# A change to a kernel

A Trainium2 kernel in raw Bass. Each change is traced through the code before it is run; then its result is given, and at the end why.

## The inputs

The reference program's inputs, by name, type and shape:

~~~text
x: float32 [3125, 128]
src: int32 [100000]
dst: int32 [100000]
edge_attr_32: float32 [100000, 32]
edge_type_8: int32 [100000]
edge_weight: float32 [100000]
L0_gnn_weight: float32 [128, 128]
L0_gnn_bias: float32 [128]
L0_gnn_bn_gamma: float32 [128]
L0_gnn_bn_beta: float32 [128]
L1_gnn_weight: float32 [8, 128, 128]
L2_gnn_att: float32 [8, 32]
L3_gnn_Wq: float32 [128, 128]
L3_gnn_bq: float32 [128]
L3_gnn_Wk: float32 [128, 128]
L3_gnn_bk: float32 [128]
L3_gnn_Wv: float32 [128, 128]
L3_gnn_bv: float32 [128]
L3_gnn_We: float32 [32, 8]
L3_gnn_be: float32 [8]
L3_gnn_Wo: float32 [128, 128]
L3_gnn_bo: float32 [128]
~~~

## The kernel

This version passes the check below. Parts that the changes do not touch are left out, as marked.

~~~python
import concourse.bass as bass
from concourse import mybir
from contextlib import ExitStack
F32 = mybir.dt.float32
BF16 = mybir.dt.bfloat16
I32 = mybir.dt.int32
ALU = mybir.AluOpType
ACT = mybir.ActivationFunctionType
AXX = mybir.AxisListType.X
ENG = mybir.EngineType
P = 128
N = 3125
F = 128
# ... lines 14 to 16 left out
HEADS = 8
HD = F // HEADS
NB = -(-N // P)
NBX = NB + 1
# ... lines 21 to 25 left out
REC = 16
# ... lines 27 to 29 left out
BODY = 16
QUAD = 4
HALF = 8
# ... lines 33 to 51 left out
T_REAL = -(-E // P) + NB - 1
# ... lines 53 to 55 left out
QUADS = SPAN // QUAD
DEEP = 4
HOTS = 6
# ... lines 59 to 61 left out
AHEAD = 3
# ... lines 63 to 80 left out
STAGES = 2
# ... lines 82 to 84 left out
TAIL = NQ_FULL - 8
TABS = 9
FOURS = -(-NB // QUAD)
GAT_PARTS = tuple(slice(QUAD * i, QUAD * i + QUAD) for i in range(FOURS - 2)) + (slice(QUAD * (FOURS - 2), NB),)
GAT_STORES = (slice(0, 12), slice(12, 20), slice(20, NB))
LAST_Q = NQ_FULL - len(GAT_PARTS)
# ... lines 91 to 96 stand in the diff
DENSE_FROM = END_AT + 12
DENSE = tuple(range(DENSE_FROM + DENSE_STEP, LAST_Q - 2, DENSE_STEP))
SIDE = tuple(t - (QUAD if t // QUAD in DENSE else 0) for t in range(32, T_REAL - 24, 60))
DENSE_TILES = tuple(QUAD * q + j for q in DENSE for j in range(QUAD))
DENSE_HOTS, WORK_MASKS = 6, 2
DENSE_PARTS = tuple(range(-(-NB * i // 5), -(-NB * (i + 1) // 5)) for i in range(5))
# ... lines 103 to 109 left out
assert SPAN * 2 * F + QUAD * F + 2 * QUAD * HEADS <= T * REC and SPAN * (F + 1) + AHEAD * HALF + (TURNED + HOTS) * QUAD * F + STAGES * QUAD * (F + 1) <= T * REC and ROUNDS * SPAN == T and RING % 2 == RING % AHEAD == 0
# ... lines 111 to 113 left out
def gnn(nc, a, out):
    ctx = ExitStack()
    with ctx:
        def sb(name, shape, dt=F32):
            return ctx.enter_context(nc.sbuf_tensor(name, shape, dt))
        def sem(name):
            return ctx.enter_context(nc.semaphore(name))
# ... lines 121 to 133 left out
        work = sb("work", [P, T * REC])
        scores = sb("scores", [P, T * HEADS])
        flags = sb("flags", [P, CE + 1], BF16)
        X = sb("X", [P, NB, F])
        nodes = sb("nodes", [P, NBX, F])
        acc = sb("acc", [P, NBX, F + HEADS])
        arena = sb("arena", [P, AHEAD * HALF * P + 5 * T])
        dst_local = sb("dst_local", [P, T + BODY])
# ... lines 142 to 152 left out
        iota = sb("iota", [P, P])
# ... lines 154 to 164 left out
        wqkv = sb("wqkv", [P, 3, F])
        wo = sb("wo", [P, F])
        vecs = sb("vecs", [P, 7, F])
# ... lines 168 to 196 left out
        banks = ctx.enter_context(nc.psum_tensor("banks", [P, 8, QUAD * P], F32))
        psA = banks[:, 0:4, :].rearrange("p b (a c) -> p (b a) c", c=256)
        psT = banks[:, 4:6, :].rearrange("p b (q c) -> p b q c", c=P)
# ... lines 200 to 205 left out
        flat_acc_0 = acc[:, :, :].rearrange("p b f -> p (b f)")
        recs = work[:, 0:EC * REC].rearrange("p (c w) -> p c w", w=REC)
        H = work[:, 0:NB * F].rearrange("p (b f) -> p b f", f=F)
        H2 = work[:, NB * F:2 * NB * F].rearrange("p (b f) -> p b f", f=F)
        zero_rows = work[:, 2 * NB * F:2 * NB * F + max(TM_A - P_CUT * EC // P, TM_B - (E - P_CUT * EC) // P) * MSG]
        sc_t = scores[:, :].rearrange("p (t h) -> p t h", h=HEADS)
        msg_ring = work[:, 0:SPAN * MSG].rearrange("p (s w) -> p s w", w=MSG)
        seq0 = SPAN * MSG + AHEAD * HALF
        msg_seq = work[:, seq0:seq0 + SPAN * MSG].rearrange("p (i s f) -> p i s f", i=RING, f=MSG)
        group_rows = [work[:, c * P * REC:(c + 1) * P * REC] for c in range(TC - 1)] + [
# ... lines 216 to 220 left out
        src_local = work[:, SPAN * MSG:SPAN * MSG + AHEAD * HALF]
        oht0 = SPAN * MSG + AHEAD * HALF
        onehot_tq = work[:, oht0:oht0 + TURNED * QUAD * P].rearrange("p (r q c) -> p r q c", q=QUAD, c=P)
        ohq0 = oht0 + TURNED * QUAD * P
        onehot_q = work[:, ohq0:ohq0 + HOTS * QUAD * P].rearrange("p (r q c) -> p r q c", q=QUAD, c=P)
        stage0 = ohq0 + HOTS * QUAD * P
        stage = work[:, stage0:stage0 + STAGES * QUAD * MSG].rearrange("p (r s w) -> p r s w", r=STAGES, w=MSG)
        quad_bank = [psA[:, 2 * i:2 * i + 2, :].rearrange("p a (b c) -> p (a b) c", c=P) for i in range(4)]
        ps_turn = [psT[:, 0, :, :], psT[:, 1, :, :], quad_bank[0], quad_bank[1]]
        ps_got = [psG[:, 0, :, :], psG[:, 1, :, :], quad_bank[2], quad_bank[3]]
        row_ring = work[:, 0:SPAN * F].rearrange("p (s w) -> p s w", w=F)
        dense0 = SPAN * F
        half = NB * F // 2
        node_parts = [part.bitcast(BF16).rearrange("p (b f) -> p b f", f=F) for part in (
            work[:, dense0:dense0 + half], work[:, dense0 + half:dense0 + 2 * half],
            acc[:, :, :].rearrange("p b f -> p (b f)")[:, 2 * T:2 * T + half])]
        dense0 += 2 * half
        dense_hot = work[:, dense0:dense0 + DENSE_HOTS * QUAD * P // 2].bitcast(BF16)\
            .rearrange("p (r e) -> p r e", e=QUAD * P)
        dense0 += DENSE_HOTS * QUAD * P // 2
        dense_mask = [work[:, dense0 + r * QUAD * P:dense0 + (r + 1) * QUAD * P] for r in range(WORK_MASKS)] + [
            arena[:, r * QUAD * P:(r + 1) * QUAD * P] for r in range(NREL - WORK_MASKS)]
        flat_nodes = nodes[:, :, :].rearrange("p b f -> p (b f)")
        dense_key = flat_nodes[:, 0:2 * QUAD * P].rearrange("p (r e) -> p r e", e=QUAD * P).bitcast(I32)
        dense_src, dense_rel = (flat_nodes[:, i * QUAD * P:(i + 1) * QUAD * P] for i in (2, 3))
        gat_ring = work[:, 0:SPAN * (F + HEADS)].rearrange("p (s w) -> p s w", w=F + HEADS)
        kv_ring = work[:, 0:SPAN * 2 * F].rearrange("p (s w) -> p s w", w=2 * F)
        prod = work[:, SPAN * 2 * F:SPAN * 2 * F + QUAD * F]
        raw0 = SPAN * 2 * F + QUAD * F
        raws = work[:, raw0:raw0 + 2 * QUAD * HEADS].rearrange("p (a w) -> p a w", a=2)
        span_oh = arena[:, 0:SPAN * P].rearrange("p (q j c) -> p q j c", j=QUAD, c=P)
        spare = SPAN * P
        seg_a = arena[:, spare:spare + P]
        seg_b = arena[:, spare + P:spare + 2 * P]
        turned = arena[0:HEADS, spare + 2 * P:spare + 3 * P]
        sc_ring = arena[:, spare + 3 * P:spare + 6 * P].rearrange("p (c w) -> p c w", c=CHUNKS)
        spare += 6 * P
        ends_sel = arena[:, spare:spare + 2 * BODY].rearrange("p (a t) -> p a t", a=2)
        ends_in = arena[0:HEADS, spare + 2 * BODY:spare + 4 * BODY].rearrange("p (a t) -> p a t", a=2)
        carry = arena[0:HEADS, spare + 4 * BODY:spare + 6 * BODY + 1]
        carry_col = arena[:, spare + 6 * BODY + 2:spare + 6 * BODY + 4]
        rescale = arena[0:HEADS, spare + 6 * BODY + 4:spare + 6 * BODY + 7]
# ... lines 263 to 272 left out
        sum_sets = banks[:, 2:8, :].rearrange("p b (a c) -> p (b a) c", c=256)
        quad_bases = maps[:, 0:N_BASES].rearrange("p (c v) -> p c v", v=QUAD + 1)
        scan_in = [onehot[:, 0, 4 * i:4 * i + 4, :] for i in range(2)]
        scan_id = [onehot[:, 1, 4 * i:4 * i + 4, :] for i in range(2)]
        ids_row = [onehot[0:HEADS, 2, :, :].rearrange("p a b -> p (a b)")[:, 0:T],
                   onehot[0:HEADS, 0, :, :].rearrange("p a b -> p (a b)")[:, 0:T]]
        same_row = [onehot[0:HEADS, 1, :, :].rearrange("p a b -> p (a b)")[:, 0:T],
                    flat_acc_0[0:HEADS, T:2 * T]]
        rel_oh = arena[:, N_OH:N_OH + REL_BUFS * QUAD * P].rearrange("p (q j c) -> p q j c", j=QUAD, c=P)
# ... lines 282 to 287 stand in the diff
        src_i = scores[:, EC:2 * EC].bitcast(I32)
        typ_i = scores[:, 2 * EC:3 * EC].bitcast(I32)
        w_in = scores[:, 3 * EC:4 * EC]
        key = scores[:, 4 * EC:5 * EC]
        hit = scores[:, 5 * EC:6 * EC]
        cnt = scores[:, 6 * EC:7 * EC]
# ... lines 294 to 296 left out
        flat_acc = acc[:, :, :].rearrange("p b f -> p (b f)")
# ... lines 298 to 301 left out
        ident = ident_w[:, HEADS:HEADS + P]
        place_i = acc[:, :, :].rearrange("p b f -> p (b f)")[:, 0:EC].bitcast(I32)
        sort_rec = acc[:, :, :].rearrange("p b f -> p (b f)")[:, EC:EC + HALF * REC].rearrange(
            "p (c w) -> p c w", w=REC)
        dst_id = acc[:, :, :].rearrange("p b f -> p (b f)")[:, 0:T]
        map_tmp = onehot[:, :, :, :].rearrange("p a b c -> p (a b c)")[:, 0:T]
        map_tmp2 = onehot[:, :, :, :].rearrange("p a b c -> p (a b c)")[:, T:2 * T]
        map_rhs = acc[:, :, :].rearrange("p b f -> p (b f)")[:, T:2 * T]
        tile_no = acc[:, :, :].rearrange("p b f -> p (b f)")[:, 2 * T:3 * T]
        tile_no_i = tile_no.bitcast(I32)
        place_t = acc[:, :, :].rearrange("p b f -> p (b f)")[:, 3 * T:4 * T].bitcast(I32)
        place_t2 = idx_a[:, 0:T]
        def bc(ap, n):
            return ap.rearrange("p (k o) -> p k o", o=1).to_broadcast([ap.shape[0], ap.shape[1], n])
        def rep(ap, n):
            return ap.rearrange("p (o k) -> p o k", o=1).to_broadcast([ap.shape[0], n, ap.shape[1]])
        def blocks_of(engine, row, first, n, top=NB):
# ... lines 319 to 363 left out
        oh_rdy = sem("oh_rdy")
# ... lines 365 to 376 left out
        acc_used = sem("acc_used")
# ... lines 378 to 403 left out
        ln_sd = sem("ln_sd")
        ln_rs = sem("ln_rs")
        h_blk = sem("h_blk")
        h_rdy = sem("h_rdy")
        h_t = sem("h_t")
        h_t_sb = sem("h_t_sb")
# ... lines 410 to 415 stand in the diff
        bn_mm = sem("bn_mm")
        bn_var = sem("bn_var")
        bn_sd = sem("bn_sd")
        out_done = sem("out_done")
        dense_out = sem("dense_out")
        dense_in = [sem(f"dense_in{i}") for i in range(2)]
# ... lines 422 to 447 left out
        def landed(n, q):
            k = q % QUADS
            rows = [[min(QUAD, T_REAL - QUAD * r) - sum(t // QUAD == r for t in beside_tiles)
                     for r in range(k, NQ_FULL, QUADS)] for beside_tiles in (SIDE + DENSE_TILES, SIDE_ATT, SIDE_ATT)]
            return sent(k) + 16 * (sum(sum(r) for r in rows[:n]) + sum(rows[n][:q // QUADS + 1]))
        at_in = {"1": 0, "2": 1, "3": 2}
        at_beside = {ph: tuple(len(range(k, len(SIDE), 2)) + n * len(range(k, len(SIDE_ATT), 2)) for k in range(2))
                     for n, ph in enumerate(("2", "3"))}
# ... lines 456 to 460 left out
        tab_2 = [k + (i < len(GAT_STORES)) for i, k in enumerate(tab_1)]
        tab_at = {1: tab_1, 2: tab_2, 3: [k + (i < len(KV_PARTS)) for i, k in enumerate(tab_2)]}
        def attr_rounds(engine, start, stop, first, second, steps=range(ATT_STEPS)):
# ... lines 464 to 467 left out
                        second(g, i - 1)
            if stop - start == 1:
                round_(start)
            else:
                with engine.Fori(start, stop) as g:
                    round_(g)
# ... lines 474 to 483 stand in the diff
                engine.wait_ge(h_blk, at_blk[n] + b + 1)
            else:
                engine.wait_ge(h_rdy, at_rdy[n] + 1)
        def wait_if(engine, semaphore, value):
            if not (isinstance(value, int) and value == 0):
                engine.wait_ge(semaphore, value)
# ... lines 490 to 494 left out
        def field_out(copy, engine, s):
# ... lines 496 to 498 left out
            ts = slice(c * P, c * P + k)
            ps = psT[:, s % 2, :, 0:k]
            if w == 0:
                ins = copy(fields[:, 0:4, ts], ps)
            elif w == 1:
                ins = copy(fields[:, 4, ts], ps[:, 0, :])
            else:
                h = 4 * (w - 2)
                ins = copy(sc_t[:, ts, h:h + 4].rearrange("p t h -> p h t"), ps)
# ... lines 508 to 519 left out
        def pout(b):
            return psA[:, 4 * (b % 2):4 * (b % 2) + 4, :].rearrange("p a b -> p (a b)")
        @block.sync
        def _(sp):
            def edge_rows(dst, name, done):
                for rows in (slice(0, EP16), slice(EP16, EP)):
                    sp.dma_start(dst[rows, :], a[name].rearrange("(p c) -> p c", c=EC)[rows, :]).then_inc(done, 16)
# ... lines 527 to 545 left out
            sp.dma_start(rec.rearrange("(p c) w -> p (c w)", c=EC), work[:, 0:EC * REC]).then_inc(rec_out, 16)
# ... lines 547 to 549 left out
            with sp.If(unsorted):
                sp.wait_ge(so_pass, 1)
                sp.dma_start(work[:, 0:EC * REC], rec2.rearrange("(p c) w -> p (c w)", c=EC)).then_inc(so_in, 16)
# ... lines 553 to 556 left out
            def side_store(idx, tiles):
                k = len(tiles)
                with nc.allow_non_contiguous_dma("one index of each partition, for the rows of a tile"):
# ... lines 560 to 569 left out
            def load_turned(n, table, ring):
# ... lines 571 to 573 left out
                rows = ()
                for q in range(NQ_FULL):
# ... lines 576 to 582 left out
                    if 0 <= i < len(SIDE_ATT):
                        if k == 0:
                            sp.wait_ge(beside_out[i % 2], 16 * (at[i % 2] + i // 2))
                        if k % 2 == 0:
                            _, rows = nc.values_load_multi_w_load_instructions(
# ... lines 588 to 590 left out
                        for j in range(SIDE_ROWS):
                            row = SIDE_ROWS * k + j
                            sp.dma_start(beside[row:row + 1, i % 2, 0:width],
                                         table[bass.ds(rows[SIDE_ROWS * (k % 2) + j], 1), :]).then_inc(beside_in[i % 2], 16)
# ... lines 595 to 675 left out
            for b in range(NB):
                sp.wait_ge(h_out, NB + b + 1)
# ... lines 678 to 684 left out
            for i, t in enumerate(SIDE):
                if i >= 2:
                    sp.wait_ge(beside_out[i % 2], 16 * (i // 2))
                for g in range(0, P, BODY):
                    if keys and DENSE[keys[0]] - 2 * DENSE_STEP <= t // QUAD - 2 * QUADS + 2 * g // BODY:
                        load_keys(keys.pop(0))
                    _, rows = nc.values_load_multi_w_load_instructions(
# ... lines 692 to 703 left out
            for i, bs in enumerate(GAT_STORES):
                sp.wait_ge(h_out, 2 * NB + bs.stop)
# ... lines 706 to 709 left out
            for i, k in enumerate(KV_PARTS):
                sp.wait_ge(h_out, 3 * NB + b0 + k)
                sp.dma_start(kv_table[b0 * P:(b0 + k) * P, :].rearrange("(b p) w -> p b w", p=P),
                             kv_stage[:, b0:b0 + k, :]).then_inc(tab_out[i], 16)
# ... lines 714 to 716 left out
            sp.wait_ge(h_out, 4 * NB + half)
            sp.dma_start(out[0:half * P, :].rearrange("(b p) f -> p b f", p=P), X[:, 0:half, :])\
                .then_inc(out_done, 16)
            sp.wait_ge(h_out, 5 * NB)
            sp.dma_start(out[half * P:(NB - 1) * P, :].rearrange("(b p) f -> p b f", p=P), X[:, half:NB - 1, :])\
                .then_inc(out_done, 16)
            sp.dma_start(out[(NB - 1) * P:N, :], X[0:NLAST, NB - 1, :]).then_inc(out_done, 16)
            sp.wait_ge(out_done, 48)
        @block.gpsimd
        def _(pool):
# ... lines 727 to 729 left out
            nc.gpsimd.iota(iota_i[:], pattern=[[1, P]], base=0, channel_multiplier=0).then_inc(iota_set, 1)
            nc.gpsimd.iota(node_no_i[:], pattern=[[1, 1]], base=0, channel_multiplier=1).then_inc(iota_set, 1)
            nc.gpsimd.iota(tile_no_i, pattern=[[1, T]], base=0, channel_multiplier=0).then_inc(iota_set, 1)
# ... lines 733 to 738 left out
            nc.gpsimd.affine_select(out=head_mask[:], in_=head_mask[:], compare_op=ALU.is_ge, fill=0.0, base=0,
                                    pattern=[[-HD, HEADS]], channel_multiplier=1).then_inc(iota_set, 1)
# ... lines 741 to 747 left out
            pool.wait_ge(h_t, NB)
# ... lines 749 to 816 left out
            for n, table, ring in ((2, gat_table, gat_ring), (3, kv_table, kv_ring)):
                if n == 3:
                    pool.wait_ge(acc_used, 1)
                    nc.gpsimd.memset(acc[:, :, :], 0.0).then_inc(added, 2 * HALF)
# ... lines 821 to 831 left out
        def _(act):
# ... lines 833 to 835 left out
            for rows in (slice(0, NLAST16), slice(NLAST16, NLAST)):
                act.dma_start(X[rows, NB - 1, :], a["x"][(NB - 1) * P:N, :][rows, :]).then_inc(x_in, 16)
# ... lines 838 to 861 left out
            def std(n):
                act.wait_ge(ln_var, at_ln[n - 1] + 1)
                nc.scalar.activation(col[:, 4, :], col[:, 3, :], ACT.Sqrt).then_inc(ln_sd, 1)
            def part_rows(n, i, bs, to):
                act.wait_ge(ln_var, at_ln[n] + i + 1)
                nc.scalar.activation(col[:, 4, bs], col[:, 3, bs], ACT.Sqrt).then_inc(ln_sd, 1)
                act.wait_ge(ln_rs, at_ln[n] + i + 1)
                return [lambda b=b: nc.scalar.activation(to(b), X[:, b, :], ACT.Relu, bias=col[:, 6, b:b + 1],
                                                         scale=col[:, 5, b:b + 1]).then_inc(h_blk, 1)
                        for b in range(bs.start, bs.stop)]
            def norm(n, b):
                if b in early:
                    if b == 0:
                        act.wait_ge(ln_rs, at_ln[n] + 1)
                    nc.scalar.activation(H[:, b, :], X[:, b, :], ACT.Relu, bias=col[:, 6, b:b + 1],
                                         scale=col[:, 5, b:b + 1]).then_inc(h_blk, 1)
            def transpose_out(n, b):
                act.wait_ge(h_t, n * NB + b + 1)
                nc.scalar.activation(hT[:, b % 2, :], psT[:, b % 2, 0, :], ACT.Copy).then_inc(h_t_sb, 1)
            def soft_out(n, ex):
# ... lines 882 to 889 left out
                def together(q):
                    act.wait_ge(apart_rdy, (n - 1) * NQ_FULL + q + 1)
                    nc.scalar.activation(span_oh[:, q % QUADS, :, :], span_oh[:, q % QUADS, :, :], ACT.Relu,
                                         bias=ones[:, 0:1], scale=-1.0).then_inc(oh_rdy, 1)
# ... lines 894 to 929 left out
            for b in range(NB):
                if b + 1 < NB:
                    transpose_out(0, b + 1)
                act.wait_ge(h_mm, b + 1)
                nc.scalar.activation(nodes[:, b, :], pout(b)[:, 0:F], ACT.Copy).then_inc(h_out, 1)
# ... lines 935 to 953 left out
            for q in range(NQ_FULL):
# ... lines 955 to 958 left out
                nc.scalar.activation(onehot_tq[:, q % TURNED, :, :], ps_turn[q % DEEP], ACT.Copy).then_inc(oht_rdy, 1)
# ... lines 960 to 970 left out
            part_starts = [p.start for p in REL_PARTS]
            held = {"rows": []}
            def norm_next():
                if not held["rows"] and part_starts:
                    i = len(REL_PARTS) - len(part_starts)
                    part_starts.pop(0)
                    held["rows"] = part_rows(1, i, REL_PARTS[i], lambda b: nodes[:, b, :])
                if held["rows"]:
                    held["rows"].pop(0)()
# ... lines 980 to 982 left out
            for b in range(NB):
                new_part = b + 1 in [p.start for p in REL_PARTS]
                if b + 2 not in [p.start for p in REL_PARTS]:
# ... lines 986 to 990 left out
                act.wait_ge(h_mm, NB + b + 1)
                if b >= TABS:
                    act.wait_ge(tab_out[b % TABS], 16 * (b // TABS + tab_late[b % TABS]))
                nc.scalar.activation(rel_stage[:, b % TABS, 0:REL_ACT], pout(b)[:, 0:REL_ACT], ACT.Copy)\
# ... lines 995 to 997 left out
            def apart(q):
                if q >= REL_BUFS:
                    act.wait_ge(agg, at_agg["1"] + QUAD * (q - REL_BUFS + 1))
                for t in range(QUAD * q, QUAD * q + QUAD):
                    ins = nc.scalar.activation(rel_oh[:, q % REL_BUFS, t % QUAD, :], iota[:, :], ACT.Abs,
                                               bias=dst_local[:, t:t + 1], scale=-1.0)
                ins.then_inc(apart_rdy, 1)
            def together(q):
                act.wait_ge(apart_rdy, q + 1)
                nc.scalar.activation(rel_oh[:, q % REL_BUFS, :, :], rel_oh[:, q % REL_BUFS, :, :], ACT.Relu,
                                     bias=ones[:, 0:1], scale=-1.0).then_inc(oh_rdy, 1)
            def copy_ids(m):
                act.wait_ge(ids_turned, m + 1)
                nc.scalar.activation(scan_id[m % 2], spare_bank.rearrange("p (j c) -> p j c", c=P), ACT.Copy).then_inc(ids_copied, 1)
# ... lines 1012 to 1018 left out
            def four_out(i):
                b, k = QUAD * i, min(QUAD, NB - QUAD * i)
                act.wait_ge(h_t, 2 * NB + b + k)
                if i >= 2:
                    act.wait_ge(h_mm, 2 * NB + QUAD * (i - 1))
                nc.scalar.activation(h4T[:, i % 2, 0:k, :], banks[:, i, :].rearrange("p (q c) -> p q c", c=P)[:, 0:k, :],
                                     ACT.Copy).then_inc(h_t_sb, k)
            for i, bs in enumerate(GAT_PARTS):
                for row in part_rows(2, i, bs, lambda b: acc[:, b, 0:F]):
                    row()
                if 0 < i < len(GAT_PARTS) - 1:
                    four_out(i - 1)
                if i == len(GAT_PARTS) - 2:
                    four_out(i)
# ... lines 1033 to 1044 stand in the diff
        @block.tensor
        def _(pe):
            def node_products(n, weights):
                def wait_block(b):
                    if n < 4:
                        wait_rows(pe, n, b)
                    elif b == 0:
                        pe.wait_ge(h_rdy, at_rdy[n] + 1)
                rows = nodes if n == 1 else H
                wait_block(0)
                nc.tensor.transpose(psT[:, 0, 0, :], rows[:, 0, :], ident).then_inc(h_t, 1)
                part_starts = [p.start for p in REL_PARTS] if n == 1 else []
                def turn_next(b):
                    wait_block(b + 1)
                    nc.tensor.transpose(psT[:, (b + 1) % 2, 0, :], rows[:, b + 1, :], ident).then_inc(h_t, 1)
                for b in range(NB):
                    if b + 1 < NB and b + 1 not in part_starts:
                        turn_next(b)
                    pe.wait_ge(h_t_sb, n * NB + b + 1)
                    if b >= 2:
                        pe.wait_ge(h_out, n * NB + b - 1)
                        if n == 1:
                            pe.wait_ge(h_out_act, b - 1)
                    if n == 4 and b + 2 == nodes_part(1).start:
                        pe.wait_ge(h_rdy, at_rdy[n] + 2)
                    at = 0
                    for w in weights:
                        width = w.shape[1] * (w.shape[2] if len(w.shape) > 2 else 1)
                        ins = nc.tensor.matmul(pout(b)[:, at:at + width], hT[:, b % 2, :], w, start=True, stop=True)
                        at += width
                    ins.then_inc(h_mm, 1)
                    if b + 1 in part_starts:
                        turn_next(b)
            def turn_four(i):
                b, k = QUAD * i, min(QUAD, NB - QUAD * i)
                wait_rows(pe, 2, b + k - 1)
                for j in range(k):
                    ins = nc.tensor.transpose(banks[:, i, j * P:(j + 1) * P], acc[:, b + j, 0:F], ident)
                ins.then_inc(h_t, k)
            def head_products(i):
                b, k = QUAD * i, min(QUAD, NB - QUAD * i)
                pe.wait_ge(h_t_sb, 2 * NB + b + k)
                for j in range(k):
                    ins = nc.tensor.matmul(banks[:, i, 16 * j:16 * (j + 1)], h4T[:, i % 2, j, :],
                                           att_blk[:], start=True, stop=True)
                ins.then_inc(h_mm, k)
            def soft_pass(n, rows, width, sum_rows):
                ph = f"{n}"
                def fetch(q, blocks):
# ... lines 1094 to 1096 left out
                    for j in range(QUAD):
                        ins = nc.tensor.matmul(psG[:, q % 2, j, 0:width], oht_ring[r][:, j * P:(j + 1) * P], rows(blocks[j]),
# ... lines 1099 to 1105 left out
                def sum_quad(q, places):
# ... lines 1107 to 1109 left out
                    pe.wait_ge(oh_rdy, at_oh[ph] + q + 1)
# ... lines 1111 to 1117 left out
                def turn_scores(i, q):
                    pe.wait_ge(quad_rdy, at_quad[ph] + min(q, NQ_FULL))
                    pe.wait_ge(diff_rdy, at_chunk[ph] + i - 1)
                    nc.tensor.transpose(turn_bank[:, 0:P], sc_ring[:, (i - 1) % CHUNKS, :], ident).then_inc(sc_turned, 1)
# ... lines 1122 to 1133 left out
                def turn_shifts(i):
                    pe.wait_ge(diff_rdy, at_chunk[ph] + i)
                    nc.tensor.transpose(link_bank[:, 64:64 + P], seg_a, ident).then_inc(diff_turned, 1)
# ... lines 1137 to 1225 left out
            for s, (c, w) in enumerate(turns):
# ... lines 1227 to 1231 left out
                rows = group_rows[c].rearrange("p (e w) -> p e w", w=REC)
# ... lines 1233 to 1237 left out
            pe.wait_ge(h_out, NB)
            def turn(q):
                pe.wait_ge(oh_rdy, q + 1)
# ... lines 1241 to 1266 left out
            for h in range(TM // HALF):
# ... lines 1268 to 1270 left out
                pe.wait_ge(oh_rdy, at_oh["0b"] + h + 1)
# ... lines 1272 to 1290 left out
            node_products(1, [w_rel[:, 0:4, :], w_rel[:, 4:8, :]])
            def turn_ids(m):
                pe.wait_ge(ids_wide, m + 1)
                pe.wait_ge(ids_copied, m)
                for j in range(min(QUAD, BODIES - QUAD * m)):
                    ins = nc.tensor.transpose(spare_bank[:, j * P:(j + 1) * P], scan_in[m % 2][:, j, :], ident)
                ins.then_inc(ids_turned, 1)
            def spread_ends(i):
                row, half = (0, 0, P - 1, P - 1, 0)[i], slice((i % 2) * (T // 2), (i % 2 + 1) * (T // 2))
                pe.wait_ge(ids_copied, SETS)
                pe.wait_ge(ends_copied, i)
                what = dst_id[:, half] if i < 4 else dst_local[:, 0:T:BODY]
                nc.tensor.matmul(spare_bank[0:HEADS, 0:what.shape[1]], ident[:, row:row + 1].to_broadcast([P, HEADS]), what,
                                 start=True, stop=True).then_inc(tile_ends, 1)
            def dense_part(k, s):
# ... lines 1306 to 1311 left out
                for b in DENSE_PARTS[s] if s < len(DENSE_PARTS) else ():
                    n = k * NB + b
                    pe.wait_ge(hot_rdy, n + 1)
                    for i, part in enumerate(node_parts):
# ... lines 1316 to 1318 left out
                for r in DENSE_REL.get(s, ()):
                    if r == 0:
                        pe.wait_ge(mask_rdy, (k + 1) * NREL)
                        nc.tensor.matmul(spare_bank, nil[:, 0:P], rep(nil[:, 0:P], QUAD), start=True, stop=False)
# ... lines 1323 to 1326 left out
                    if r == NREL - 1:
                        ins = nc.tensor.matmul(spare_bank, nil[:, 0:P], rep(nil[:, 0:P], QUAD), start=False, stop=True)
                    ins.then_inc(mask_used, 1)
            pe.wait_ge(h_out, 2 * NB)
            pe.wait_ge(h_out_act, NB)
            zero_blocks(True)
            for q in range(NQ_FULL):
# ... lines 1334 to 1339 left out
                pe.wait_ge(oh_rdy, at_oh["1"] + q + 1)
                if q in DENSE:
                    pe.wait_ge(dense_set, DENSE.index(q) + 1)
                else:
                    pe.wait_ge(quad_dma[q % QUADS], landed(0, q))
                for i, t in enumerate(SIDE):
# ... lines 1346 to 1359 left out
                        head_products(i - 3)
            turn_four(4)
            head_products(3)
            head_products(4)
            turn_four(5)
            turn_four(6)
# ... lines 1366 to 1372 stand in the diff
        def _(dve):
            V = nc.vector
            def drain():
                dve.drain()
            def row_stats(b0, b1):
                for b in range(b0, b1):
                    V.bn_stats(stats[:, b, :], X[:, b, :])
            def row_vars(bs):
                drain()
                V.tensor_tensor(col[:, 0, bs], stats[:, bs, 1], stats[:, bs, 4], ALU.add)
                V.tensor_tensor(col[:, 1, bs], stats[:, bs, 1], stats[:, bs, 4], ALU.subtract)
                V.tensor_tensor(col[:, 2, bs], stats[:, bs, 2], stats[:, bs, 5], ALU.add)
                drain()
                V.tensor_tensor(col[:, 3, bs], col[:, 1, bs], col[:, 1, bs], ALU.mult)
                V.tensor_scalar(col[:, 7, bs], col[:, 0, bs], 0.5, None, ALU.mult)
                drain()
                V.scalar_tensor_tensor(col[:, 2, bs], col[:, 3, bs], F / 4.0, col[:, 2, bs], ALU.mult, ALU.add)
                drain()
                V.tensor_scalar(col[:, 3, bs], col[:, 2, bs], 1.0 / F, LN_EPS, ALU.mult, ALU.add).then_inc(ln_var, 1)
            def row_scales(count, bs):
                dve.wait_ge(ln_sd, count)
                V.reciprocal(col[:, 5, bs], col[:, 4, bs])
                drain()
                V.scalar_tensor_tensor(col[:, 6, bs], col[:, 7, bs], -1.0, col[:, 5, bs], ALU.mult, ALU.mult)\
                    .then_inc(ln_rs, 1)
            def layernorm(n):
                row_stats(0, NB)
                row_vars(slice(0, NB))
                V.tensor_tensor(H[:, late, :], X[:, late, :], bc(col[:, 7, late], F), ALU.subtract)
                row_scales(at_ln[n - 1] + 1, slice(0, NB))
                V.scalar_tensor_tensor(H[:, late, :], H[:, late, :], 0.0, bc(col[:, 5, late], F), ALU.max, ALU.mult)\
                    .then_inc(h_rdy, 1)
            def block_out(n, b, put):
                dve.wait_ge(h_mm, n * NB + b + 1)
                put(b, pout(b)).then_inc(h_out, 1)
            def soft_pass(n, f0, weights, score):
                ph, d0 = f"{n}", (F if f0 == 0 else 0)
                def segments(ch):
# ... lines 1411 to 1416 left out
                    V.tensor_tensor(ends_sel, rep(tile_sel[:], 2), bc(seg_b[:, ::P - 1], BODY), ALU.mult)\
                        .then_inc(ends_rdy, 1)
                def carries(ch):
# ... lines 1420 to 1429 left out
                    for d in range(2):
                        ins = V.tensor_tensor(carry_exp[:, d, :].rearrange("p (t h) -> p t h", h=HEADS),
                                              rep(ident[0:HEADS, 0:HEADS], BODY),
                                              bc(carry[:, d * (BODY + 1):d * (BODY + 1) + BODY], HEADS), ALU.mult)
# ... lines 1434 to 1461 left out
                def scale_first(ch, block):
# ... lines 1463 to 1465 left out
                    rows = acc[:, bass.ds(block, 1), f0:f0 + F].rearrange("p o (h d) -> p (o h) d", d=HD)
                    V.tensor_tensor(rows, rows, bc(by, HD), ALU.mult).then_inc(scaled, 1)
                    den = acc[:, bass.ds(block, 1), d0:d0 + HEADS]
                    V.tensor_tensor(den, den, by.rearrange("p (o h) -> p o h", o=1), ALU.mult).then_inc(scaled, 1)
# ... lines 1470 to 1475 left out
                def weigh(i, k, q):
                    if 0 <= q - 8 < NQ_FULL:
                        dve.wait_ge(ex_rdy, at_chunk[ph] + i - 1)
                        rows, ex = weights(QUAD * ((q - 8) % QUADS))
# ... lines 1480 to 1482 left out
                        rows = rows.rearrange("p s (h d) -> p s h d", d=HD)
                        V.tensor_tensor(rows, rows, ex.rearrange("p s (h o) -> p s h o", o=1)
                                        .to_broadcast([P, QUAD, HEADS, HD]), ALU.mult).then_inc(wgt_rdy, 1)
# ... lines 1486 to 1512 left out
            def shares(eps_op, f0):
                den, d0 = H2[:, :, 0:HEADS], (F if f0 == 0 else 0)
                V.tensor_scalar(den, acc[:, 0:NB, d0:d0 + HEADS], 1e-10, None, eps_op)
                drain()
                V.reciprocal(den, den)
                drain()
                for i in range(2):
                    bs = nodes_part(i)
                    k = bs.stop - bs.start
                    ins = V.tensor_tensor(H[:, bs, :].rearrange("p b (h d) -> p b h d", d=HD),
                                          acc[:, bs, f0:f0 + F].rearrange("p b (h d) -> p b h d", d=HD),
                                          den[:, bs, :].rearrange("p b (h o) -> p b h o", o=1)
                                          .to_broadcast([P, k, HEADS, HD]), ALU.mult)
                    if f0:
                        ins.then_inc(h_rdy, 1)
                if not f0:
                    ins.then_inc(acc_used, 1)
# ... lines 1530 to 1559 left out
            V.tensor_tensor(X[:, :, :], X[:, :, :], H, ALU.add).then_inc(work_free, 1)
# ... lines 1561 to 1704 left out
            for m in range(3):
# ... lines 1706 to 1723 left out
                if m == 2:
                    ps = psA[:, 0:2, :].rearrange("p a b -> p (a b)")
                    V.tensor_copy(maps[96:P, B_COL:B_COL + TM_B + HALF], ps[96:P, 0:TM_B + HALF])
                    V.tensor_scalar(src_lo_b, ps[:, 0:TM_B], float(P), None, ALU.mult)
                    drain()
                    continue
                for c in range(2):
                    ps = psA[:, 4 * m + 2 * c:4 * m + 2 * c + 2, :].rearrange("p a b -> p (a b)")[:, 0:T // 2]
                    cs = slice(c * (T // 2), (c + 1) * (T // 2))
                    V.tensor_copy(maps[32 * m:32 * m + 32, cs], ps[32 * m:32 * m + 32, :])
                    V.tensor_scalar((src_lo if m else block_lo)[:, cs], ps, float(P), None, ALU.mult)
                    if m == 0:
                        V.tensor_scalar(map_tmp2[:, c * NH:(c + 1) * NH], ps[:, ::QUAD], float(NBX - QUAD), None, ALU.min)
# ... lines 1737 to 1739 left out
                for c in range(2):
                    ps = psA[64:96, 2 * c:2 * c + 2, :].rearrange("p a b -> p (a b)")[:, 0:T // 2]
                    V.tensor_tensor(maps[64:96, c * (T // 2):(c + 1) * (T // 2)].rearrange("p (q j) -> p q j", j=QUAD),
                                    ps.rearrange("p (q j) -> p q j", j=QUAD),
                                    bc(map_tmp2[64:96, c * NH:(c + 1) * NH], QUAD), ALU.subtract)
# ... lines 1745 to 1756 left out
            V.tensor_tensor(dst_local[:, 0:T], fields[:, 0, :], block_lo[:], ALU.subtract)
# ... lines 1758 to 1762 left out
            V.tensor_scalar(map_tmp, dst_local[:, 0:T], float(P), None, ALU.is_lt)
            V.tensor_scalar(map_tmp2, dst_local[:, 0:T], 0.0, None, ALU.is_ge)
# ... lines 1765 to 1776 left out
            V.tensor_tensor(fields[:, 0, :], fields[:, 0, :], tile_no, ALU.subtract)
            drain()
            V.tensor_tensor(fields[:, 0, :], fields[:, 0, :], map_tmp, ALU.mult)
            drain()
            V.tensor_tensor(idx_a[:, 0:T], fields[:, 0, :], tile_no, ALU.add).then_inc(tiles_set, 1)
            def hot_deep(i):
# ... lines 1783 to 1790 stand in the diff
            for i, q in enumerate(ORDER):
                if i + HOTS - 1 < NQ_FULL:
                    hot_deep(i + HOTS - 1)
                dve.wait_ge(got, i + 1)
                if q < NQ_A:
                    to, made = msg_ring[:, QUAD * (q % QUADS):QUAD * (q % QUADS) + QUAD, :], quad_rdy
                    if q >= QUADS:
                        dve.wait_ge(quad_dma[q % QUADS], sent(q % QUADS, q // QUADS))
                        for n, t in enumerate(SIDE_L0):
                            if t // QUAD == q - QUADS:
                                dve.wait_ge(apart_in[n % 2], 16 * (n // 2 + 1))
                else:
                    j = q - NQ_A
                    to, made = stage[:, j % STAGES, :, :], stage_rdy
                    if j >= STAGES:
                        dve.wait_ge(stage_out[j % STAGES], 16 * (j // STAGES))
                V.tensor_tensor(to[:, :, 0:F], ps_got[i % DEEP],
                                bc(weight[:, QUAD * q:QUAD * q + QUAD], F), ALU.mult)
                V.tensor_copy(to[:, :, F], src_f[:, QUAD * q:QUAD * q + QUAD]).then_inc(made, 1)
# ... lines 1810 to 1812 left out
            V.tensor_copy(iota_ps, iota[:, :])
            drain()
            def prepare(h):
# ... lines 1816 to 1823 left out
                V.tensor_tensor(onehot[:, b, :, :], rep(iota_ps, HALF), bc(local, P), ALU.is_equal).then_inc(oh_rdy, 1)
            dve.wait_ge(oh_rdy, at_oh["0b"])
# ... lines 1826 to 1833 left out
            for i in range(2):
                bs = nodes_part(i)
                dve.wait_ge(sums_done, i + 1)
                V.tensor_tensor(H[:, bs, :], block_sums[:, bs, :], rep(vecs[:, 0, :], bs.stop - bs.start), ALU.add)\
# ... lines 1838 to 1842 left out
            fold(H, bn[:, 1, :])
# ... lines 1844 to 1846 left out
            for i in range(2):
                bs = nodes_part(i)
                V.tensor_tensor(H[:, bs, :], H[:, bs, :], rep(bn[:, 0, :], bs.stop - bs.start), ALU.subtract)\
# ... lines 1850 to 1855 left out
            V.reciprocal(bn[:, 3, :], bn[:, 2, :])
            drain()
            V.tensor_tensor(bn[:, 3, :], bn[:, 3, :], vecs[:, 1, :], ALU.mult)
            drain()
            def rel_out(b, ps):
                if b >= TABS:
                    dve.wait_ge(tab_out[b % TABS], 16 * (b // TABS + tab_late[b % TABS]))
                return V.tensor_copy(rel_stage[:, b % TABS, REL_ACT:1024], ps[:, REL_ACT:1024])
            made = 0
            for i, bs in enumerate(REL_PARTS):
                n = bs.stop - bs.start
                mid = bs.start + n // 2
# ... lines 1868 to 1897 left out
            def widen(m):
                k = min(QUAD, BODIES - QUAD * m)
                V.tensor_copy(scan_in[m % 2][:, 0:k, :].rearrange("p a (t h) -> p (a t) h", h=HEADS),
                              bc(dst_id[:, QUAD * BODY * m:BODY * (QUAD * m + k)], HEADS)).then_inc(ids_wide, 1)
# ... lines 1902 to 1931 left out
            V.tensor_reduce(tile_sel[:], ident.rearrange("p (t h) -> p t h", h=HEADS), AXX, ALU.add)
            V.tensor_reduce(head_sel[:], ident.rearrange("p (t h) -> p h t", h=HEADS), AXX, ALU.add)
# ... lines 1934 to 1940 left out
            V.tensor_tensor(sc_t, sc_t, rep(be[:], T), ALU.add)
            def dense_quad(k):
# ... lines 1943 to 1951 left out
                for b in range(NB):
# ... lines 1953 to 1955 left out
                    V.tensor_scalar(dense_hot[:, n % DENSE_HOTS, :], dense_src, thr[:, b:b + 1], node_no[:, 0:1],
                                    ALU.subtract, ALU.is_equal).then_inc(hot_rdy, 1)
                dve.wait_ge(hot_used, (k + 1) * NB)
                for r in range(NREL):
                    V.scalar_tensor_tensor(dense_mask[r], dense_rel, float(r), spare_bank,
                                           ALU.is_equal, ALU.mult).then_inc(mask_rdy, 1)
# ... lines 1962 to 1967 left out
            for i, part in enumerate(node_parts):
                for b in range(0, NB, 5):
                    V.tensor_copy(part[:, b:b + 5, :], nodes[:, b:b + 5, :])
                    drain()
                    if i < 2:
                        V.tensor_tensor(nodes[:, b:b + 5, :], nodes[:, b:b + 5, :], part[:, b:b + 5, :], ALU.subtract)
                drain()
            V.memset(nodes[:, 0, 0:1], 0.0).then_inc(parts_set, 1)
            for k in range(len(DENSE)):
                dense_quad(k)
            def heads_out(i):
                b, k = QUAD * i, min(QUAD, NB - QUAD * i)
                dve.wait_ge(h_mm, 2 * NB + b + k)
                ps = banks[:, i, 0:16 * k].rearrange("p (j w) -> p j w", w=16)
                V.tensor_copy(acc[:, b:b + k, F:F + HEADS], ps[:, :, 0:HEADS])
                V.tensor_copy(s_dst[:, b:b + k, :], ps[:, :, HEADS:2 * HEADS]).then_inc(h_out, k)
            for i, bs in enumerate(GAT_PARTS):
                dve.wait_ge(sums_done, 2 + i + 1)
                V.tensor_tensor(X[:, bs, :], X[:, bs, :], block_sums[:, bs, :], ALU.add)
                drain()
                row_stats(bs.start, bs.stop)
                row_vars(bs)
                row_scales(at_ln[2] + i + 1, bs)
                if i >= 3:
                    heads_out(i - 3)
            for i in range(len(GAT_PARTS) - 3, FOURS):
# ... lines 1994 to 1996 left out
            V.memset(acc[:, :, :], 0.0).then_inc(added, 2 * HALF)
            def gat_score(q, to):
                r = q % QUADS
                raw = raws[:, q % 2, :].rearrange("p (s h) -> p s h", h=HEADS)
                V.tensor_tensor(raw, psG[:, q % 2, :, 0:HEADS], gat_ring[:, QUAD * r:QUAD * r + QUAD, F:F + HEADS], ALU.add)\
                    .then_inc(sum_rdy, 1)
                dve.wait_ge(sum_rdy, q + 1)
# ... lines 2004 to 2020 stand in the diff
                V.tensor_tensor(prod.rearrange("p (s w) -> p s w", w=F), psG[:, q % 2, :, :],
                                kv_ring[:, QUAD * r:QUAD * r + QUAD, 0:F], ALU.mult).then_inc(prod_rdy, 1)
                dve.wait_ge(prod_rdy, q + 1)
                V.tensor_reduce(raw, prod.rearrange("p (s d) -> p s d", d=HD), AXX, ALU.add).then_inc(sum_rdy, 1)
                dve.wait_ge(sum_rdy, NQ_FULL + q + 1)
                V.scalar_tensor_tensor(to, raw, float(HD) ** -0.5, scores[:, QUAD * HEADS * q:QUAD * HEADS * (q + 1)],
                                       ALU.mult, ALU.add).then_inc(quad_rdy, 1)
            soft_pass(3, HEADS, lambda s: (kv_ring[:, s:s + QUAD, F:2 * F], kv_ring[:, s:s + QUAD, F - HEADS:F]), kv_score)
            shares(ALU.add, HEADS)
            for b in range(NB):
                block_out(4, b, lambda b, ps: V.tensor_tensor(X[:, b, :], X[:, b, :], ps[:, 0:F], ALU.add))
# ... lines 2032 to 2048 left out
~~~

## The check

Each version is built for the chip and then run in the instruction-level simulator with its race detector on. The run must end, and the outputs must be finite and agree with the reference within bounds. A version can fail by a data race, a semaphore race, a deadlock, NaN or inf, wrong values, a read of memory that it has not written, or a refusal by the build. The simulator fills memory that was never written with NaN and refuses most reads of bytes that still belong to an earlier tile.

## Change 1, to the kernel above

~~~diff
--- before.py
+++ after.py
@@ -91,6 +91,7 @@
 REL_PARTS = (slice(0, 5), slice(5, 13), slice(13, NB))
 REL_ACT = 512
 KV_PARTS = (7, 7, 6, 4, 1)
+NORM_PARTS = (slice(0, 4), slice(4, 11), slice(11, NB))
 SET_AT = 4
 END_AT = SET_AT + SETS + 2
 DENSE_STEP = 9
@@ -282,6 +283,8 @@
         spare_bank = banks[:, 7, :]
         beside = bn[:, :, :].rearrange("p (s a) f -> p s (a f)", s=2)
         rel_stage = work[:, NB * F:NB * F + TABS * NREL * F].rearrange("p (r w) -> p r w", r=TABS)
+        rows_t = arena[:, 0:NB * F].rearrange("p (b f) -> p b f", f=F)
+        scan_den = work[:, 4 * NB * F:4 * NB * F + NB * HEADS].rearrange("p (b h) -> p b h", h=HEADS)
         kv_stage = work[:, 2 * NB * F:4 * NB * F].rearrange("p (b w) -> p b w", w=2 * F)
         h4T = work[:, 2 * NB * F:2 * NB * F + 2 * QUAD * P].rearrange("p (r q c) -> p r q c", r=2, c=P)
         dst_i = scores[:, 0:EC].bitcast(I32)
@@ -410,6 +413,8 @@
         h_mm = sem("h_mm")
         h_out = sem("h_out")
         h_out_act = sem("h_out_act")
+        q_mm = sem("q_mm")
+        q_out = sem("q_out")
         tab_out = [sem(f"tab_out{i}") for i in range(TABS)]
         msgs_done = sem("msgs_done")
         bn_in = sem("bn_in")
@@ -474,10 +479,10 @@
         def nodes_part(i):
             return slice(0, NB // 2) if i == 0 else slice(NB // 2, NB)
         early, late = range(NB // 2), slice(NB // 2, NB)
-        rows_by_act = [NB // 2, NB, NB, NB // 2]
+        rows_by_act = [NB // 2, NB, NB, NB]
         at_blk = [sum(rows_by_act[:n]) for n in range(4)]
         at_rdy = [sum(k < NB for k in rows_by_act[:n]) for n in range(5)]
-        ln_parts = [1, len(REL_PARTS), len(GAT_PARTS), 1]
+        ln_parts = [1, len(REL_PARTS), len(GAT_PARTS), len(NORM_PARTS)]
         at_ln = [sum(ln_parts[:n]) for n in range(4)]
         def wait_rows(engine, n, b):
             if b < rows_by_act[n]:
@@ -1033,12 +1038,20 @@
             for i in range(FOURS - 2, FOURS):
                 four_out(i)
             soft_out(2, lambda c: gat_ring[:, BODY * c:BODY * (c + 1), F:F + HEADS])
-            std(4)
-            norm(3, 0)
-            norm(3, 1)
+            rows = part_rows(3, 0, NORM_PARTS[0], lambda b: H[:, b, :])
+            starts = [p.start for p in NORM_PARTS]
             for b in range(NB):
-                norm(3, b + 2)
-                transpose_out(3, b)
+                if rows:
+                    rows.pop(0)()
+                if rows and b == 0:
+                    rows.pop(0)()
+                if b + 1 in starts:
+                    i = starts.index(b + 1)
+                    rows = part_rows(3, i, NORM_PARTS[i], lambda b: H[:, b, :])
+                    rows.pop(0)()
+                act.wait_ge(h_t, 3 * NB + b + 1)
+                nc.scalar.activation(rows_t[:, b, :], psT[:, b % 2, 0, :], ACT.Copy).then_inc(h_t_sb, 1)
+            act.wait_ge(q_mm, FOURS)
             soft_out(3, lambda c: kv_ring[:, BODY * c:BODY * (c + 1), F - HEADS:F])
             for b in range(NB):
                 transpose_out(4, b)
@@ -1366,7 +1379,26 @@
             head_products(5)
             head_products(6)
             soft_pass(2, lambda r: s_dst[:, bass.ds(r, 1), :], HEADS, lambda s: gat_ring[:, s, :])
-            node_products(3, [wqkv[:, :, :]])
+            wait_rows(pe, 3, 0)
+            nc.tensor.transpose(psT[:, 0, 0, :], H[:, 0, :], ident).then_inc(h_t, 1)
+            for b in range(NB):
+                if b + 1 < NB:
+                    wait_rows(pe, 3, b + 1)
+                    nc.tensor.transpose(psT[:, (b + 1) % 2, 0, :], H[:, b + 1, :], ident).then_inc(h_t, 1)
+                pe.wait_ge(h_t_sb, 3 * NB + b + 1)
+                if b >= 2:
+                    pe.wait_ge(h_out, 3 * NB + b - 1)
+                nc.tensor.matmul(pout(b)[:, 0:2 * F], rows_t[:, b, :], wqkv[:, 1:3, :], start=True, stop=True)\
+                    .then_inc(h_mm, 1)
+            pe.wait_ge(h_out, 4 * NB)
+            for i in range(FOURS):
+                if i >= 4:
+                    pe.wait_ge(q_out, i - 3)
+                for b in range(QUAD * i, min(QUAD * (i + 1), NB)):
+                    ins = nc.tensor.matmul(banks[:, i % 4, P * (b % QUAD):P * (b % QUAD + 1)], rows_t[:, b, :],
+                                           wqkv[:, 0, :], start=True, stop=True)
+                ins.then_inc(q_mm, 1)
+            pe.wait_ge(q_out, FOURS)
             soft_pass(3, lambda r: nodes[:, bass.ds(r, 1), :], F, lambda s: kv_ring[:, s, F - HEADS:2 * F])
             node_products(4, [wo[:]])
         @block.vector
@@ -1783,8 +1815,10 @@
                 q = ORDER[i]
                 if i >= HOTS:
                     dve.wait_ge(tr_done, i - HOTS + 1)
-                V.tensor_tensor(onehot_q[:, i % HOTS, :, :], rep(iota[:, :], QUAD),
-                                bc(dst_local[:, QUAD * q:QUAD * q + QUAD], P), ALU.is_equal).then_inc(oh_rdy, 1)
+                for j in range(QUAD):
+                    ins = V.tensor_scalar(onehot_q[:, i % HOTS, j, :], iota[:, :],
+                                          dst_local[:, QUAD * q + j:QUAD * q + j + 1], None, ALU.is_equal)
+                ins.then_inc(oh_rdy, 1)
             dve.wait_ge(group_t, 2 * TC + 4)
             for i in range(HOTS - 1):
                 hot_deep(i)
@@ -2004,17 +2038,52 @@
                 V.scalar_tensor_tensor(to, raws[:, q % 2, :], 0.2, raws[:, q % 2, :], ALU.mult, ALU.max)\
                     .then_inc(quad_rdy, 1)
             soft_pass(2, 0, lambda s: (gat_ring[:, s:s + QUAD, 0:F], gat_ring[:, s:s + QUAD, F:F + HEADS]), gat_score)
-            shares(ALU.max, 0)
-            drain()
-            V.tensor_tensor(X[:, :, :], X[:, :, :], H, ALU.add)
-            drain()
-            layernorm(4)
-            def kv_out(b, ps):
-                V.tensor_tensor(nodes[:, b, :], ps[:, 0:F], vecs[:, 3, :], ALU.add)
-                return V.tensor_tensor(kv_stage[:, b, :], ps[:, F:3 * F],
-                                       vecs[:, 4:6, :].rearrange("p a f -> p (a f)"), ALU.add)
-            for b in range(NB):
-                block_out(3, b, kv_out)
+            den = scan_den[:, :, :]
+            V.tensor_scalar(den, acc[:, 0:NB, F:F + HEADS], 1e-10, None, ALU.max)
+            drain()
+            V.reciprocal(den, den)
+            drain()
+            def kv_out(b):
+                block_out(3, b, lambda b, ps: V.tensor_tensor(
+                    kv_stage[:, b, :], ps[:, 0:2 * F], vecs[:, 4:6, :].rearrange("p a f -> p (a f)"), ALU.add))
+            made = 0
+            for i, bs in enumerate(NORM_PARTS):
+                k, mid = bs.stop - bs.start, (bs.start + bs.stop) // 2
+                ins = V.tensor_tensor(H[:, bs, :].rearrange("p b (h d) -> p b h d", d=HD),
+                                      acc[:, bs, 0:F].rearrange("p b (h d) -> p b h d", d=HD),
+                                      den[:, bs, :].rearrange("p b (h o) -> p b h o", o=1)
+                                      .to_broadcast([P, k, HEADS, HD]), ALU.mult)
+                if i == len(NORM_PARTS) - 1:
+                    ins.then_inc(acc_used, 1)
+                if i == 2:
+                    kv_out(made)
+                    made += 1
+                drain()
+                V.tensor_tensor(X[:, bs, :], X[:, bs, :], H[:, bs, :], ALU.add)
+                if i == 2:
+                    kv_out(made)
+                    made += 1
+                drain()
+                row_stats(bs.start, mid)
+                if i:
+                    kv_out(made)
+                    made += 1
+                row_stats(mid, bs.stop)
+                if i == 2:
+                    kv_out(made)
+                    made += 1
+                row_vars(bs)
+                if i:
+                    kv_out(made)
+                    made += 1
+                row_scales(at_ln[3] + i + 1, bs)
+            for b in range(made, NB):
+                kv_out(b)
+            for i in range(FOURS):
+                b, k = QUAD * i, min(QUAD, NB - QUAD * i)
+                dve.wait_ge(q_mm, i + 1)
+                V.tensor_tensor(nodes[:, b:b + k, :], banks[:, i % 4, 0:k * P].rearrange("p (q c) -> p q c", c=P),
+                                rep(vecs[:, 3, :], k), ALU.add).then_inc(q_out, 1)
             V.tensor_tensor(X[:, :, :], X[:, :, :], rep(vecs[:, 6, :], NB), ALU.add)
             def kv_score(q, to):
                 r, raw = q % QUADS, raws[:, q % 2, :]
~~~

### Trace

1. Hunks in order.
- `NORM_PARTS` = blocks 0-3, 4-10, 11-24.
- `rows_t` = arena[0:3200]; `scan_den` = work[12800:13000].
- New semaphores `q_mm`, `q_out`.
- `rows_by_act[3]` goes 12 to 25, and `ln_parts[3]` goes 1 to 3.
- ACT: rows made in three parts, transposed copies go to `rows_t`, then a wait on `q_mm`.
- PE: key/value products per block (banks 0 and 2), then query products in fours (banks 0-3).
- `hot_deep`: four `tensor_scalar` in place of one `tensor_tensor`.
- DVE: shares, residual, statistics by part with `kv_out` woven in; queries written to `nodes` four blocks at a time.

2. Counters. `at_blk[3]` = 12+25+25 = 62, unchanged, and ACT now gives 25 increments of `h_blk`. `at_rdy[4]` drops from 2 to 1. Is an `h_rdy` increment removed to match? `layernorm(4)` gave one and is gone. `shares(ALU.add, HEADS)` gives two, so the last product's waits of 2 and 3 are met exactly. `GAT_PARTS` has 6 parts, so `at_ln[3]` = 1+3+6 = 10. `ln_var`, `ln_sd` and `ln_rs` go to 11, 12, 13, and both `part_rows(3, i, ...)` and `row_scales(at_ln[3] + i + 1, bs)` use those values. `h_t`, `h_t_sb`, `h_mm` and `h_out` each gain 25 in this phase, as their later users expect; the query products count on `q_mm` alone.

3. ACT by hand. Part 0 returns rows 0-3. b=0 makes rows 0 and 1; b=1 row 2; b=2 row 3. At b=3 the list is empty and 4 is in `starts`, so part 1 opens and row 4 is made. Then b makes row b+1, until b=10 opens part 2 and makes row 11. b=23 makes row 24; at b=24 the list is empty and 25 is no start. No pop on an empty list.

4. Can DVE, ACT and PE wait in a ring? At part 1, DVE does `kv_out(0)` before `row_vars`, then `kv_out(1)` before `row_scales`. Product 1 needs row 2 (made at ACT b=1) and copy 1, neither of which needs `ln_var` 12. ACT reaches b=3 after `h_t` 78, which is transpose 2, issued in PE trip 1. At part 2, DVE does `kv_out(2)` to `kv_out(5)` before `ln_var` 13 and `kv_out(6)` before waiting `ln_sd` 13. Product 6 needs row 7, in part 1. ACT reaches b=10 after transpose 9, in PE trip 8; trip 7 asks `h_out` 75+6, given by `kv_out(5)`. Trip 8 issues its transpose before its own `h_out` wait. No ring. `made` ends at 7 and the loop covers 7 to 24.

5. PSUM. Transpose b+1 rewrites the bank of b-1; trip b-1 waited `h_t_sb` 75+b, which is copy b-1. Product b rewrites the bank of b-2 after `h_out` 75+b-1, its evacuation. Width 256 stays in one 2 KiB bank. Query fours begin after `pe.wait_ge(h_out, 4 * NB)`; i=4 takes bank 0 after `q_out` 1, i=6 bank 2 after `q_out` 3. Each matmul has start and stop on its own columns. The Trainium skill's PSUM page says the first flag clears bits over the bank but not data, so finished neighbours survive. The last four has k=1: bank 2, columns 0-127, read as 0:128. `pe.wait_ge(q_out, FOURS)` frees banks and `nodes` before the next pass.

6. `rows_t` over `span_oh`. Does a copy overwrite one-hots still read? ACT writes after `h_t` 75+b+1; the Trainium skill's TensorE page says MATMULs complete in program order, so the earlier pass's reads are finished. Other way round: the next pass's `together` on ACT follows `act.wait_ge(q_mm, FOURS)`. The writer of `apart_rdy` in the soft pass is on left-out lines; ACT holds that wait, and DVE waits all seven `q_mm` too. Arena holds at least 3072+5T columns, above 3200.

7. `scan_den` bounds. `E` and `T` are on left-out lines. `kv_stage` already needs 16T at or above 12800. The `(p c)` layout with N=3125 does not give T, so whether 16T reaches 13000 is not provable; it needs T of 813 or more. `flat_acc` places up to 4T in 3536 columns, so T is at most 884. With `T` a multiple of `SPAN` (plausibly 32), 832 and 864 fit, while 800 alone would not. `scan_den` does not meet `kv_stage` (ends at 12800), and only DVE touches it here, with drains between its write, reciprocal and reads.

8. H, X and acc. H part i is written by DVE, read into X after a drain, and then overwritten by ACT after `ln_var`, which follows further drains. ACT's blocks and DVE's next part are disjoint. `acc_used` fires on the last part's product; the earlier acc reads are drained before it, so the pool memset follows every read. The whole-X bias add comes after all `q_mm`, which imply every row was read from X and transposed. kv gathers overwrite H and `kv_stage`; the stores wait up to `h_out` 100, later than the last transpose. The gather's own waits are left out, but nothing now reads work after that point: query products read arena.

9. Values. `wqkv[:, 1:3, :]` gives keys and values in columns 0-255, with biases `vecs[:, 4:6]`; queries use `wqkv[:, 0, :]` with `vecs[:, 3]`. `lhsT` is the transposed row block. The same results as before.

10. `hot_deep`. Scalar `dst_local[:, QUAD*q+j]` is a [P,1] fp32 pointer against iota [P,128], the form `dense_hot` also uses. Is the scalar stale? It was written long before, past drains and `dve.wait_ge(group_t, ...)`. The increment sits on the fourth of four instructions on a strict FIFO engine. The reuse wait `tr_done` stands before all four.

11. Forecast: no fault follows from printed lines. The riskiest access is ACT and PE use of `rows_t` inside the one-hot area, closed by `act.wait_ge(q_mm, FOURS)`; second is the end of `scan_den`, which rests on T. A pass is expected.

Verdict before the run: it passes the check (chance of passing: 83 in 100).

### Result

The version passed the check. It also gave the right result on a Trainium2 chip.

## Why change 1 passed

A near version failed with a data race:

~~~text
RaceCondition: Single-core race (core 0)
WRITE(work) without proper synchronization with prior op READ(work) which is PE instruction #8806, but this WRITE is only synchronized with PE instructions through #8805. The current op is SDMA packets on SWDGE queue 0 (qPoolDynamic) engines 0,1,2,3,4,5,6,7,8,9,10,11,12,13,14,15 (#2382 on engine 0).
Prior Instruction I-106118 :  PE Matmult wait:S[h_out]>=100 out=[dt.float32@banks_set:[[4096, 128], [1, 128]]] in=[dt.float32@wqkv_set:[[384, 128], [1, 128]], dt.float32@work_set+3200:[[13056, 128], [1, 128]]] start_tensor_calc=True stop_tensor_calc=True tile_size=(128, 128) tile_position=(0, 0) 
[cut]
~~~

From that version to this one:

~~~diff
--- before.py
+++ after.py
@@ -284,5 +284,5 @@
         beside = bn[:, :, :].rearrange("p (s a) f -> p s (a f)", s=2)
         rel_stage = work[:, NB * F:NB * F + TABS * NREL * F].rearrange("p (r w) -> p r w", r=TABS)
-        rows_t = work[:, NB * F:2 * NB * F].rearrange("p (b f) -> p b f", f=F)
+        rows_t = arena[:, 0:NB * F].rearrange("p (b f) -> p b f", f=F)
         scan_den = work[:, 4 * NB * F:4 * NB * F + NB * HEADS].rearrange("p (b h) -> p b h", h=HEADS)
         kv_stage = work[:, 2 * NB * F:4 * NB * F].rearrange("p (b w) -> p b w", w=2 * F)
@@ -1052,4 +1052,5 @@
                 act.wait_ge(h_t, 3 * NB + b + 1)
                 nc.scalar.activation(rows_t[:, b, :], psT[:, b % 2, 0, :], ACT.Copy).then_inc(h_t_sb, 1)
+            act.wait_ge(q_mm, FOURS)
             soft_out(3, lambda c: kv_ring[:, BODY * c:BODY * (c + 1), F - HEADS:F])
             for b in range(NB):
~~~

The risk lies in the query products. They run after `pe.wait_ge(h_out, 4 * NB)`, when every key/value evacuation is done, yet they still read all 25 transposed blocks. In the near version `rows_t` lay in `work[:, NB * F:2 * NB * F]`. The message names a PE Matmult that waits for `h_out` at 100 and reads `work_set+3200`, the place of block 0. An SDMA write to `work` from the Pool queue was ordered only through PE #8805, while that read is #8806. The writer is likely a gather into `kv_ring`; the message does not name its destination columns, and its issuing lines are not printed.

Here `rows_t = arena[:, 0:NB * F]` takes those reads out of `work`. It puts them under `span_oh`, which the soft pass with `n` = 3 rewrites. `act.wait_ge(q_mm, FOURS)` stands before `soft_out(3, ...)`, so ACT writes no one-hot before the seventh group is done. DVE also waits for each `q_mm` value up to 7 before its soft pass.

The rule comes from the message: a write must be ordered after the last prior read. A count that covers the key/value products does not cover the query products behind them. The arena placement without the ACT wait was not run.

The trace in hindsight. Steps 6 and 8 decided it: one-hot writes wait for `q_mm`, and "query products read arena". Step 7 guessed "`SPAN` (plausibly 32), 832 and 864 fit": the message prints a row of 13056 for `work`, so T = 13056 / 16 = 816, which is not a multiple of 32. The 813 or more it asked for is met, and `scan_den` ends at 13000, 56 columns short of the end; that doubt is closed. Step 8 says "nothing now reads work after that point": false, since the last `kv_stage` store is issued after `h_out` 100 and reads `work`. Step 6 left the writer of `apart_rdy`, and step 8 the gather's waits, on left-out lines; the passing run found no race there.

To carry over. When a product is split so that part of it runs after the count that releases a buffer, check that every later reader of that buffer is covered, and if its operand moves elsewhere, that the next writers there wait for the new count.
